# A change to a kernel

A Trainium2 kernel in raw Bass. Each change is traced through the code before it is run; then its result is given, and at the end why.

## The reference

~~~python
import numpy as np
import jax
import jax.numpy as jnp
def _softmax(x, axis=-1):
    return jax.nn.softmax(x, axis=axis)
def _gelu(x):
    return jax.nn.gelu(x, approximate=True)
def _silu(x):
    return jax.nn.silu(x)
def _sigmoid(x):
    return jax.nn.sigmoid(x)
def _layernorm(x, axis=-1, eps=1e-05):
    m = jnp.mean(x, axis=axis, keepdims=True)
    v = jnp.var(x, axis=axis, keepdims=True)
    return (x - m) / jnp.sqrt(v + eps)
def _scatter_add(tgt, idx, src, axis=0):
    return tgt.at[idx].add(src)
def _segment_sum(src, seg, n):
    return jax.ops.segment_sum(src, seg, n)
kernel_name = 'mk_recurrent_d1_jaxref_r8_88a42d'
def setup_inputs(seed: int=0):
    np.random.seed(seed)
    _w = jnp.asarray
    def _L0_attn_setup():
        import jax, jax.numpy as jnp
        import numpy as np
        B, S, M = (1, 256, 256)
        H, HKV, D = (32, 8, 64)
        SW = 128
        WAVELENGTH = 150000.0
        SCALE = D ** (-0.25)
        NEG = -1000000000.0
        def _cos_sin(seq_len, dtype):
            half = D // 2
            inv_freq = 1.0 / WAVELENGTH ** (jnp.arange(half, dtype=jnp.float32) * 2.0 / D)
            t = jnp.arange(seq_len, dtype=jnp.float32)
            freqs = t[:, None] * inv_freq[None, :]
            return (jnp.cos(freqs)[None, :, None, :].astype(dtype), jnp.sin(freqs)[None, :, None, :].astype(dtype))
        def _interleaved_rope(x, cos, sin):
            x_even = x[..., ::2]
            x_odd = x[..., 1::2]
            first = x_even * cos - x_odd * sin
            second = x_odd * cos + x_even * sin
            return jnp.stack([first, second], axis=-1).reshape(x.shape)
        key = jax.random.key(seed)
        ks = jax.random.split(key, 8)
        return {'hidden_states': jax.random.normal(ks[0], (B, S, M), jnp.float32), 'Wq': jax.random.normal(ks[1], (M, H, D), jnp.float32) * 0.02, 'bq': jnp.zeros((H, D), jnp.float32), 'Wk': jax.random.normal(ks[2], (M, HKV, D), jnp.float32) * 0.02, 'bk': jnp.zeros((HKV, D), jnp.float32), 'Wv': jax.random.normal(ks[3], (M, HKV, D), jnp.float32) * 0.02, 'bv': jnp.zeros((HKV, D), jnp.float32), 'Wo': jax.random.normal(ks[4], (H, D, M), jnp.float32) * 0.02, 'bo': jnp.zeros((M,), jnp.float32), 'sinks': jax.random.normal(ks[5], (H,), jnp.float32)}
    _L0_attn_in = _L0_attn_setup()
    def _L0_ffn_setup():
        import jax, jax.numpy as jnp
        import numpy as np
        FP8_MAX = 448.0
        SCALE_EPS = 1e-07
        key = jax.random.key(seed)
        k1, k2, k3 = jax.random.split(key, 3)
        in_f, out_f = (256, 256)
        x = jax.random.normal(k1, (4, 512, in_f), dtype=jnp.float32)
        w_fp32 = jax.random.normal(k2, (out_f, in_f), dtype=jnp.float32) * (1.0 / np.sqrt(in_f))
        weight = w_fp32.astype(jnp.float8_e4m3fn).astype(jnp.float32)
        weight_scale = jnp.ones((), dtype=jnp.float32)
        bound = 1.0 / np.sqrt(in_f)
        bias = jax.random.uniform(k3, (out_f,), dtype=jnp.float32, minval=-bound, maxval=bound)
        return {'x': x, 'weight': weight, 'weight_scale': weight_scale, 'bias': bias}
    _L0_ffn_in = _L0_ffn_setup()
    _d = {'L0_attn_hidden_states': _L0_attn_in['hidden_states'], 'L0_attn_Wq': _L0_attn_in['Wq'], 'L0_attn_bq': _L0_attn_in['bq'], 'L0_attn_Wk': _L0_attn_in['Wk'], 'L0_attn_bk': _L0_attn_in['bk'], 'L0_attn_Wv': _L0_attn_in['Wv'], 'L0_attn_bv': _L0_attn_in['bv'], 'L0_attn_Wo': _L0_attn_in['Wo'], 'L0_attn_bo': _L0_attn_in['bo'], 'L0_attn_sinks': _L0_attn_in['sinks'], 'L0_ffn_weight': _L0_ffn_in['weight'], 'L0_ffn_weight_scale': _L0_ffn_in['weight_scale'], 'L0_ffn_bias': _L0_ffn_in['bias']}
    _x0 = _d['L0_attn_hidden_states']
    _d['L0_attn_hidden_states'] = jax.random.normal(jax.random.fold_in(jax.random.key(seed), 1), (8, 512, 256), dtype=_x0.dtype)
    del _x0
    return _d
def reference(L0_attn_hidden_states, L0_attn_Wq, L0_attn_bq, L0_attn_Wk, L0_attn_bk, L0_attn_Wv, L0_attn_bv, L0_attn_Wo, L0_attn_bo, L0_attn_sinks, L0_ffn_weight, L0_ffn_weight_scale, L0_ffn_bias):
    def _L0_attn_ref(hidden_states, Wq, bq, Wk, bk, Wv, bv, Wo, bo, sinks):
        import jax, jax.numpy as jnp
        import numpy as np
        B, S, M = (1, 256, 256)
        H, HKV, D = (32, 8, 64)
        SW = 128
        WAVELENGTH = 150000.0
        SCALE = D ** (-0.25)
        NEG = -1000000000.0
        def _cos_sin(seq_len, dtype):
            half = D // 2
            inv_freq = 1.0 / WAVELENGTH ** (jnp.arange(half, dtype=jnp.float32) * 2.0 / D)
            t = jnp.arange(seq_len, dtype=jnp.float32)
            freqs = t[:, None] * inv_freq[None, :]
            return (jnp.cos(freqs)[None, :, None, :].astype(dtype), jnp.sin(freqs)[None, :, None, :].astype(dtype))
        def _interleaved_rope(x, cos, sin):
            x_even = x[..., ::2]
            x_odd = x[..., 1::2]
            first = x_even * cos - x_odd * sin
            second = x_odd * cos + x_even * sin
            return jnp.stack([first, second], axis=-1).reshape(x.shape)
        b, s, _ = hidden_states.shape
        groups = H // HKV
        q = jnp.einsum('bqm,muh->bquh', hidden_states, Wq) + bq
        k = jnp.einsum('bkm,mvh->bkvh', hidden_states, Wk) + bk
        v = jnp.einsum('bkm,mvh->bkvh', hidden_states, Wv) + bv
        cos, sin = _cos_sin(s, hidden_states.dtype)
        q = _interleaved_rope(q, cos, sin) * SCALE
        k = _interleaved_rope(k, cos, sin) * SCALE
        k = jnp.repeat(k, groups, axis=2)
        v = jnp.repeat(v, groups, axis=2)
        scores = jnp.einsum('bquh,bkuh->buqk', q, k)
        pos = jnp.arange(s)
        sw_mask = jnp.abs(pos[:, None] - pos[None, :]) <= SW
        scores = jnp.where(sw_mask[None, None, :, :], scores, NEG)
        sink_logits = jnp.broadcast_to(sinks[None, :, None, None], (b, H, s, 1))
        combined = jnp.concatenate([scores, sink_logits], axis=-1)
        probs = jax.nn.softmax(combined.astype(jnp.float32), axis=-1)
        attn = probs[..., :-1].astype(hidden_states.dtype)
        out = jnp.einsum('buqk,bkuh->bquh', attn, v)
        return jnp.einsum('bquh,uhm->bqm', out, Wo) + bo
    def _L0_ffn_ref(x, weight, weight_scale, bias):
        import jax, jax.numpy as jnp
        import numpy as np
        FP8_MAX = 448.0
        SCALE_EPS = 1e-07
        scale = jnp.maximum(jnp.max(jnp.abs(x)) / FP8_MAX, SCALE_EPS)
        x_q = (x / scale).astype(jnp.float8_e4m3fn).astype(jnp.float32)
        w = weight * weight_scale
        out = jnp.einsum('bsi,oi->bso', x_q, w) + bias
        return out
    x = L0_attn_hidden_states
    xn = _layernorm(x, axis=-1)
    s = _L0_attn_ref(xn, L0_attn_Wq, L0_attn_bq, L0_attn_Wk, L0_attn_bk, L0_attn_Wv, L0_attn_bv, L0_attn_Wo, L0_attn_bo, L0_attn_sinks)
    g = _silu(_L0_ffn_ref(xn, L0_ffn_weight, L0_ffn_weight_scale, L0_ffn_bias))
    x = x + s * g
    return x
_drawn_inputs = setup_inputs
def setup_inputs(seed=0):
    import zlib
    import numpy as np
    out = dict(_drawn_inputs(seed))
    spreads = {'L0_attn_bq': (0.0, 0.8),
     'L0_attn_bk': (0.0, 0.8),
     'L0_attn_bv': (0.0, 0.1),
     'L0_attn_bo': (0.0, 0.1)}
    factors = {'L0_attn_Wq': 2.981, 'L0_attn_Wk': 2.863, 'L0_attn_sinks': 8.0, 'L0_ffn_bias': 64.0}
    for name, (base, spread) in spreads.items():
        noise = np.random.default_rng([zlib.crc32(name.encode()), seed]).standard_normal(out[name].shape)
        drawn = base * np.exp(spread * noise) if base else spread * noise
        out[name] = jnp.asarray(drawn.astype(out[name].dtype))
    for name, factor in factors.items():
        out[name] = (out[name] * factor).astype(out[name].dtype)
    return out
~~~

## The kernel

This version passes the check below. Parts that the changes do not touch are left out, as marked.

~~~python
from contextlib import ExitStack
import numpy as np
import concourse.bass as bass
import concourse.mybir as mybir
F32 = mybir.dt.float32
F32R = mybir.dt.float32r
BF16 = mybir.dt.bfloat16
U32 = mybir.dt.uint32
ALU = mybir.AluOpType
ACT = mybir.ActivationFunctionType
AX = mybir.AxisListType
P = 128
BATCH, SEQ, M = 8, 512, 256
HEADS, KV, D = 32, 8, 64
GROUP = HEADS // KV
TILES = SEQ // P
KT = M // P
QW = GROUP * D
ROT = QW + D
PW = ROT + D
HW = 2 * D + 2
QKW = GROUP * HW + 3 * D
DV = D + 1
WINDOW = 128
WAVELENGTH = 150000.0
SCALE = D ** -0.25
LN_EPS = 1e-5
FP8_MAX, SCALE_EPS = 448.0, 1e-7
MASKED = -1e30
LOWEST = -3e38
EXPONENT_BITS = 0x7F800000
FP8_MIN_NORMAL = 2.0 ** -6
ROUND_TO_4_BITS = 1.5 * 2.0 ** 20
NP = 6
SIGMOID_LOWEST = -87.0
CHUNK = 1536
W_CHUNKS, O_CHUNKS = 2 * KT, 4
N_CHUNKS = W_CHUNKS + O_CHUNKS + 1
BLOCKS = [[k for k in (t - 1, t + 1, t) if 0 <= k < TILES] for t in range(TILES)]
FIRST = [sum(len(b) for b in BLOCKS[:t]) for t in range(TILES + 1)]
CUT = [sum(len(b) - 1 for b in BLOCKS[:t]) for t in range(TILES + 1)]
NB, NCUT = FIRST[-1], CUT[-1]
def at(eng, sem, per, step, k):
    if isinstance(step, int) and per * step + k <= 0:
        return
    eng.wait_ge(sem, step * per + k)
def stand_apart(eng, passed):
    eng.sem_inc(passed, 1)
def back(step, q, n):
    return (step, q - n) if q >= n else (step - 1, q - n + TILES)
def of_group(tensor, group, width):
    return tensor[:, group * width:(group + 1) * width] if isinstance(group, int) else \
        tensor[:, bass.ds(group * width, width)]
def filling(k, q):
    return (k + 2) * TILES + q if k is not None and k < 0 else None
def run_steps(eng, step, first):
# ... lines 57 to 59 left out
    with eng.Fori(0, BATCH) as n:
        for k in (0, 1):
            step(n * KV + k, k, (k + 2, k + 1, k, (k - 1) % KV), n, k)
        with eng.Fori(1, KV // 2 - 1) as pair:
            for k in (0, 1):
                g = pair * 2 + k
                step(n * KV + g, k, (g + 2, g + 1, g, g - 1), n, k + 2, pair - 1)
        for k in (KV - 2, KV - 1):
            step(n * KV + k, k % 2, ((k + 2) % KV, (k + 1) % KV, k, k - 1), n, k)
def gated_window_attention(nc, x, w_qkv, b_qkv, w_o, b_o, sinks, w_ffn, w_scale, b_ffn, rope_cos, rope_sin, out):
    x_t = x.rearrange("b (t p) m -> b p t m", p=P)
    out_t = out.rearrange("b (t p) m -> b p t m", p=P)
    with ExitStack() as ctx:
        def sb(name, shape, dt):
            return ctx.enter_context(nc.sbuf_tensor(name, shape, dt))
        w_hi = sb("w_hi", [P, KT, KV * PW], F32R)
        w_lo = sb("w_lo", [P, KT, KV * PW], F32R)
        wo_hi = sb("wo_hi", [P, KV * KT * M], F32R)
        wo_lo = sb("wo_lo", [P, KV * KT * M], F32R)
        ffn_hi = sb("ffn_hi", [P, KT * M], F32R)
        ffn_lo = sb("ffn_lo", [P, KT * M], F32R)
        bias = sb("bias", [P, KV * PW], F32)
        ffn_bias = sb("ffn_bias", [P, M], F32)
        bo_row = sb("bo_row", [1, 2 * M], F32)
        cos = sb("cos", [P, TILES, D], F32)
        sin = sb("sin", [P, TILES, D], F32)
        neg_sink = sb("neg_sink", [P, HEADS], F32)
        scale_w = sb("scale_w", [P, 1], F32)
        ident = sb("ident", [P, P], F32)
        ident_r = sb("ident_r", [P, P], F32R)
        ident_b = sb("ident_b", [P, P], BF16)
        ones = sb("ones", [1, P], F32)
        mask = sb("mask", [P, 3 * P], F32)
        eps = sb("eps", [P, TILES], F32)
        minus_half = sb("minus_half", [P, TILES], F32)
        x_in = sb("x_in", [P, TILES, M], F32)
# ... lines 96 to 102 left out
        ffn_e = sb("ffn_e", [P, 2, M], F32)
# ... lines 104 to 131 left out
        oT_hi = sb("oT_hi", [P, 2, KT * P], F32R)
        oT_lo = sb("oT_lo", [P, 2, KT * P], F32R)
        def bank(name):
            return ctx.enter_context(nc.psum_tensor(name, [P, 512], F32))
# ... lines 136 to 138 left out
        acc = [bank(f"acc{i}") for i in range(2)]
        pv = pv_bank[:, 0:GROUP * DV].rearrange("p (h d) -> p h d", h=GROUP)
        def sem(name):
            return ctx.enter_context(nc.semaphore(name))
# ... lines 143 to 169 left out
        s_ffn_z = sem("ffn_z")
        s_ffn_clamped = sem("ffn_clamped")
        s_ffn_exp = sem("ffn_exp")
        s_ffn_sum = sem("ffn_sum")
        s_ffn_inverse = sem("ffn_inverse")
        s_gate_done = sem("gate_done")
        s_xT_pe = sem("xT_pe")
        s_xT_hi_done = sem("xT_hi_done")
        s_xT_lo_done = sem("xT_lo_done")
        s_xqT_pe = sem("xqT_pe")
        s_xqT_done = sem("xqT_done")
        s_fin_read = sem("fin_read")
        s_fin_done = sem("fin_done")
        s_proj_pe = sem("proj_pe")
        s_proj_done = sem("proj_done")
        s_turn_self = sem("turn_self")
        s_turned_done = sem("turned_done")
        s_hi_done = sem("hi_done")
        s_lo_done = sem("lo_done")
        s_v_new_done = sem("v_new_done")
        s_v_ready = sem("v_ready")
        s_qfull_pe = sem("qfull_pe")
        s_qfull_done = sem("qfull_done")
        s_kT_pe = sem("kT_pe")
        s_kT_done = sem("kT_done")
# ... lines 195 to 207 left out
        s_norm_done = sem("norm_done")
        s_oT_pe = sem("oT_pe")
        s_oT_hi_done = sem("oT_hi_done")
        s_oT_lo_done = sem("oT_lo_done")
        s_wo_pe = sem("wo_pe")
        s_dve_passed = sem("dve_passed")
        s_pool_passed = sem("pool_passed")
        s_sp_passed = sem("sp_passed")
        stage_in = [ctx.enter_context(nc.semaphore(f"stage_in{j}")) for j in range(2)]
        block = ctx.enter_context(nc.Block())
        consts = [(scale_w[:, :], w_scale.partition_broadcast(P)), (neg_sink[:, :], sinks.partition_broadcast(P)),
                  (cos[:, :, :], rope_cos), (sin[:, :, :], rope_sin), (ffn_bias[:, :], b_ffn.partition_broadcast(P)),
                  (bo_row[0:1, 0:M], b_o.rearrange("(a m) -> a m", a=1)),
                  (bo_row[0:1, M:2 * M], b_o.rearrange("(a m) -> a m", a=1)),
                  (bias[:, :], b_qkv.partition_broadcast(P))]
        half = KV * PW // 2
        chunks = [(w_qkv[k, :, j * half:(j + 1) * half], w_hi[:, k, j * half:(j + 1) * half],
                   w_lo[:, k, j * half:(j + 1) * half]) for k in range(KT) for j in range(2)]
        chunks.append((w_ffn, ffn_hi[:, :], ffn_lo[:, :]))
        wide = KV * KT * M // O_CHUNKS
        chunks += [(w_o[:, j * wide:(j + 1) * wide], wo_hi[:, j * wide:(j + 1) * wide],
                    wo_lo[:, j * wide:(j + 1) * wide]) for j in range(O_CHUNKS)]
        FFN_CHUNK = W_CHUNKS
        def staged(n):
            width = chunks[n][1].shape[-1]
            return stage[:, (n % 2) * CHUNK:(n % 2) * CHUNK + width]
        @block.sync
        def _(sp):
            def load_x(n):
                if n >= 2:
                    sp.wait_ge(s_ln_done, n - 1)
                buf, got = (x_in, s_x_got) if n % 2 == 0 else (gate, s_x_odd_got)
                sp.dma_start(buf[:, :, :], x_t[n % BATCH]).then_inc(got, 16)
            def load_chunk(n):
                if n >= 2:
                    sp.wait_ge(s_w_lo_done, n - 1)
                sp.dma_start(staged(n), chunks[n][0]).then_inc(stage_in[n % 2], 16)
            load_x(0)
            load_chunk(0)
            load_chunk(1)
            for dst, src in consts:
                sp.dma_start(dst, src).then_inc(s_const_in, 16)
            load_x(1)
            for n in range(2, W_CHUNKS + 1):
                load_chunk(n)
            load_x(2)
            load_chunk(W_CHUNKS + 1)
            for n in range(3, BATCH + 1):
                load_x(n)
                if n + W_CHUNKS - 1 < N_CHUNKS:
                    load_chunk(n + W_CHUNKS - 1)
            sp.wait_ge(s_xq_done, 2)
            sp.dma_start(x_in[:, :, :], x_t[1]).then_inc(s_x_got, 16)
            def result(n, j, x_b, out_b):
                sp.dma_start(x_res[:, :, :], x_b[:, 2 * j:2 * j + 2, :]).then_inc(s_res_got, 16)
                sp.wait_ge(s_fin_done, n * 2 + (j + 1))
                if out_b is not None:
                    sp.dma_start(out_b[:, 2 * j:2 * j + 2, :], x_res[:, :, :]).then_inc(s_out_put, 16)
                    sp.wait_ge(s_out_put, n * 32 + (16 * j - 16))
                    if not isinstance(n, int):
                        stand_apart(sp, s_sp_passed)
            result(0, 0, x_t[0], None)
            result(0, 1, x_t[0], None)
            sp.wait_ge(s_xq_done, 4)
            sp.dma_start(x_in[:, :, :], x_t[2]).then_inc(s_x_got, 16)
            with sp.Fori(1, BATCH - 2) as n:
                for j in range(2):
                    result(n, j, x_t[bass.ds(n - 1, 1)][0], out_t[bass.ds(n - 1, 1)][0])
                sp.wait_ge(s_xq_done, n * 2 + 4)
                sp.dma_start(x_in[:, :, :], x_t[bass.ds(n + 2, 1)][0]).then_inc(s_x_got, 16)
            for n in range(BATCH - 2, BATCH + 1):
                for j in range(2):
                    result(n, j, x_t[n - 1], out_t[n - 1])
                if n == BATCH - 2:
                    sp.wait_ge(s_xq_done, 2 * BATCH)
                    sp.dma_start(x_in[:, :, :], x_t[0]).then_inc(s_x_got, 16)
            sp.wait_ge(s_x_got, 16 * (BATCH // 2 + BATCH + 1))
        @block.gpsimd
        def _(pool):
# ... lines 287 to 290 left out
            nc.gpsimd.memset(v[:, :, :, :], 1.0).then_inc(s_id_memset, 1)
            nc.gpsimd.memset(ones[:, :], 1.0).then_inc(s_ones_ready, 1)
            nc.gpsimd.memset(o_norm[:, :, :], 0.0).then_inc(s_norm_done, TILES - 1)
            nc.gpsimd.memset(sink_exp[:, :, :, :], 1.0).then_inc(s_sink_done, TILES)
            nc.gpsimd.memset(oT_hi[:, :, :].bitcast(F32), 0.0).then_inc(s_oT_hi_done, TILES - 2)
            nc.gpsimd.memset(oT_lo[:, :, :].bitcast(F32), 0.0).then_inc(s_oT_lo_done, TILES - 2)
            pool.sem_inc(s_cut_done, NCUT)
            pool.wait_ge(s_id_memset, 5)
            nc.gpsimd.affine_select(out=ident[:, :], in_=ident[:, :], compare_op=ALU.not_equal, fill=1.0, base=0,
                                    pattern=[[-1, P]], channel_multiplier=1).then_inc(s_id_ready, 1)
# ... lines 301 to 304 left out
            def rstd_of(n):
                pool.wait_ge(s_ln_stat, n + 1)
                nc.gpsimd.tensor_tensor(var_eps[:, :], moments[:, :, 1], eps[:, :], ALU.add).then_inc(s_ln_eps, 1)
                pool.wait_ge(s_ln_eps, n + 1)
                nc.gpsimd.tensor_tensor(rstd[:, :], var_eps[:, :], minus_half[:, :], ALU.pow).then_inc(s_ln_rstd, 1)
            def turn(a, q):
# ... lines 311 to 314 left out
                x_qk = proj[:, slot, 0:ROT]
                cos_q = cos[:, q, :].rearrange("p (a d) -> p a d", a=1).broadcast_to([P, GROUP + 1, D])
                sin_q = sin[:, q, :].rearrange("p (a i t) -> p a i t", a=1, t=2) \
                    .broadcast_to([P, GROUP + 1, D // 2, 2])
                nc.gpsimd.tensor_tensor(turned[:, slot, :].rearrange("p (h d) -> p h d", d=D),
                                        x_qk.rearrange("p (h d) -> p h d", d=D), cos_q, ALU.mult) \
                    .then_inc(s_turn_self, 1)
                nc.gpsimd.tensor_tensor(turn_s[:, :].rearrange("p (h i t) -> p h i t", i=D // 2, t=2),
                                        x_qk.rearrange("p (h i t) -> p h i t", i=D // 2, t=2)[:, :, :, ::-1],
                                        sin_q, ALU.mult).then_inc(s_turn_self, 1)
                at(pool, s_turn_self, 2 * TILES, a, 2 * q + 2)
                nc.gpsimd.tensor_tensor(turned[:, slot, :], turned[:, slot, :], turn_s[:, :], ALU.add) \
                    .then_inc(s_turned_done, 1)
            def split_lo(a, q, par):
                at(pool, s_hi_done, 2 * TILES, a, 2 * q + 2)
                parts = qk_parts[:, par, q, 0:(GROUP + 1) * HW].rearrange("p (h w) -> p h w", w=HW)
                nc.gpsimd.tensor_tensor(parts[:, :, 0:D], turned[:, q % 2, :].rearrange("p (h d) -> p h d", d=D),
                                        parts[:, :, D:2 * D].bitcast(F32), ALU.subtract).then_inc(s_lo_done, 1)
            def finish(n, j):
                pool.wait_ge(s_fin_read, n * 2 + (j + 1))
                pool.wait_ge(s_res_got, n * 32 + (16 * j + 16))
                nc.gpsimd.tensor_tensor(x_res[:, :, :], x_res[:, :, :], gate[:, 2 * j:2 * j + 2, :], ALU.add) \
                    .then_inc(s_fin_done, 1)
            def cut(c, q):
                for n, k in enumerate(BLOCKS[q]):
                    if k == q:
                        continue
                    at(pool, s_exp_done, NB, c + 1, FIRST[q] + n + 1)
                    sign = 1 if k > q else -1
                    pr = prob[:, q % 2 * 3 + n, :].rearrange("p (h n) -> p h n", h=GROUP)
                    stand_apart(pool, s_pool_passed)
                    nc.gpsimd.affine_select(out=pr, in_=pr, compare_op=ALU.is_ge, fill=0.0, base=0,
                                            pattern=[[0, GROUP], [sign, P]], channel_multiplier=-sign) \
# ... lines 348 to 368 left out
        def _(act):
# ... lines 370 to 380 left out
            def x_high(n, k):
                act.wait_ge(s_xT_pe, n * KT + (k + 1))
                nc.scalar.activation(xT_hi[:, k, :], ring[2 - k][:, :], ACT.Copy).then_inc(s_xT_hi_done, 1)
            def xq_turned(n, k):
                act.wait_ge(s_xqT_pe, n * KT + (k + 1))
                nc.scalar.activation(xqT[:, k, :], ring[2][:, :], ACT.Copy).then_inc(s_xqT_done, 1)
            def scale_x(n):
                act.wait_ge(s_xn_done, n + (BATCH + 1))
                nc.scalar.activation(x_in[:, :, :], xn[:, :, :], ACT.Copy, scale=inv_scale[:, 0:1]) \
                    .then_inc(s_x_scaled, 1)
            def ffn_exp(b, j):
                act.wait_ge(s_ffn_clamped, b * 2 + j + 1)
                nc.scalar.activation(ffn_e[:, :, :], ffn_e[:, :, :], ACT.Exp, scale=-1.0) \
                    .then_inc(s_ffn_exp, 1)
            def exps(c, q, n):
                at(act, s_score_pe, NB, c, FIRST[q] + n + 1)
                nc.scalar.activation(prob[:, q % 2 * 3 + n, :], score[(FIRST[q] + n) % 2][:, :], ACT.Exp) \
                    .then_inc(s_exp_done, 1)
            def q_full(b, q):
                at(act, s_qfull_pe, TILES, b, q + 1)
                nc.scalar.activation(qT_full[:, q, :], ring[0][:, :], ACT.Copy).then_inc(s_qfull_done, 1)
# ... lines 402 to 407 left out
            def q_high(b, q, par):
                at(act, s_qhigh_pe, TILES, b, q + 1)
                nc.scalar.activation(qT_high[0:D + 2, q, :], ring[2][0:D + 2, :], ACT.Copy).then_inc(s_qhigh_done, 1)
                nc.scalar.activation(sink_exp[:, par, q, :], sink_arg[:, q, :], ACT.Exp).then_inc(s_sink_done, 1)
# ... lines 412 to 418 left out
            def v_aside(a, q):
                at(act, s_v_ready, 1, a, 0)
                nc.scalar.activation(v_new[:, q, :], proj[:, q % 2, ROT:PW], ACT.Copy).then_inc(s_v_new_done, 1)
            def keep_v(b, par):
                at(act, s_v_new_done, TILES, b, TILES)
                at(act, s_pv_pe, TILES, b - 1, TILES)
                nc.scalar.activation(v[:, par, :, 0:D], v_new[:, :, :], ACT.Copy).then_inc(s_v_ready, 1)
            def o_high(c, q):
                at(act, s_oT_pe, TILES, c + 1, q + 1)
                nc.scalar.activation(oT_hi[:, q % 2, :], ring[2][:, 0:KT * P], ACT.Copy).then_inc(s_oT_hi_done, 1)
            def step(it, par, groups, n=None, k=None, half=None):
                _, b, c, _ = groups
# ... lines 431 to 475 left out
            def first():
                act.wait_ge(s_inv_ready, 1)
                scale_x(0)
                for k in range(KT):
                    xq_turned(0, k)
# ... lines 481 to 484 left out
        def _(dve):
            def statistics(n, buf, tiles):
                for t in tiles:
                    nc.vector.bn_stats(stats[:, t, :], buf[:, t, :]).then_inc(s_ln_bn, 1)
            def moments_of(n):
                at(dve, s_xn_done, 1, n, 0)
                for t in range(TILES):
                    at(dve, s_ln_bn, TILES, n, t + 1)
                    stand_apart(dve, s_dve_passed)
                    last = nc.vector.bn_aggr(moments[:, t, :], stats[:, t, :])
                last.then_inc(s_ln_stat, 1)
            def normalise(n, buf, tiles):
                at(dve, s_ln_rstd, 1, n, 1)
                at(dve, s_xqT_pe, KT, n - (BATCH + 1), KT)
                for t in tiles:
                    last = nc.vector.tensor_scalar(xn[:, t, :], buf[:, t, :], moments[:, t, 0:1], rstd[:, t:t + 1],
                                                   ALU.subtract, ALU.mult)
                if TILES - 1 in tiles:
                    last.then_inc(s_xn_done, 1)
            nc.vector.memset(kT_low[D:D + 32, :, :].bitcast(F32), 1.0).then_inc(s_ones_ready, 1)
            def measure(n):
                dve.wait_ge(s_xn_done, n + 1)
                nc.vector.tensor_reduce(absmax[:, n:n + 1], xn[:, :, :], AX.XY, ALU.max,
                                        apply_absolute_value=True).then_inc(s_ln_done, 1)
            def chunk_low(n):
                dve.wait_ge(s_w_hi_done, n + 1)
                _, hi, lo = chunks[n]
                nc.vector.tensor_tensor(lo, staged(n), hi.bitcast(F32), ALU.subtract).then_inc(s_w_lo_done, 1)
# ... lines 513 to 522 left out
            def quantise(n, j):
                val, big = x_in[:, 2 * j:2 * j + 2, :], ffn_e[:, :, :]
                at(dve, s_quant_self, 6, n, 3 * j + 2)
                nc.vector.tensor_tensor(val, val, big, ALU.add).then_inc(s_quant_self, 1)
                at(dve, s_quant_self, 6, n, 3 * j + 3)
                nc.vector.tensor_tensor(xq[:, 2 * j:2 * j + 2, :], val, big, ALU.subtract).then_inc(s_xq_done, 1)
            def x_low(n, k):
                at(dve, s_xT_hi_done, KT, n, k + 1)
                nc.vector.tensor_tensor(xT_lo[:, k, :], ring[2 - k][:, :], xT_hi[:, k, :].bitcast(F32),
                                        ALU.subtract).then_inc(s_xT_lo_done, 1)
            def ffn_bias_on(b, j):
                dve.wait_ge(s_fin_done, b * 2 + (j + 1))
                dve.wait_ge(s_ffn_pe, b * 2 + (j + 1))
                nc.vector.tensor_tensor(gate[:, 2 * j:2 * j + 2, :],
                                        ring[2][:, :].rearrange("p (t m) -> p t m", t=2),
                                        ffn_bias[:, :].rearrange("p (a m) -> p a m", a=1)
                                        .broadcast_to([P, 2, M]), ALU.add).then_inc(s_ffn_z, 1)
            def ffn_clamp(b, j):
                dve.wait_ge(s_ffn_z, b * 2 + 2)
                dve.wait_ge(s_xq_done, b * 2 + 2)
                dve.wait_ge(s_gate_done, b * 2 + j + 2)
                nc.vector.tensor_scalar(ffn_e[:, :, :], gate[:, bass.ds(j * 2, 2), :], SIGMOID_LOWEST, None,
                                        ALU.max).then_inc(s_ffn_clamped, 1)
            def ffn_one_more(b, j):
                dve.wait_ge(s_ffn_exp, b * 2 + j + 1)
                nc.vector.tensor_scalar(ffn_e[:, :, :], ffn_e[:, :, :], 1.0, None, ALU.add).then_inc(s_ffn_sum, 1)
            def ffn_invert(b, j, part):
                if part == 0:
                    dve.wait_ge(s_ffn_sum, b * 2 + j + 1)
                e = ffn_e[:, part // 2, part % 2 * P:(part % 2 + 1) * P]
                nc.vector.reciprocal(e, e).then_inc(s_ffn_inverse, 1)
            def ffn_gate(b, j):
                dve.wait_ge(s_ffn_inverse, b * 8 + j * 4 + 4)
                pair = gate[:, bass.ds(j * 2, 2), :]
                nc.vector.tensor_tensor(pair, pair, ffn_e[:, :, :], ALU.mult).then_inc(s_gate_done, 1)
            def gated(n, j):
                if j == 0:
                    dve.wait_ge(s_gate_done, n * 2 + 2)
                dve.wait_ge(s_wo_pe, n * (TILES * KV) + (2 + 2 * j))
                pair = gate[:, 2 * j:2 * j + 2, :]
                nc.vector.tensor_tensor(pair, acc[j][:, :].rearrange("p (t m) -> p t m", t=2), pair, ALU.mult) \
                    .then_inc(s_fin_read, 1)
            def projected(a, g, q):
                at(dve, s_proj_pe, TILES, a, q + 1)
                at(dve, s_turned_done, TILES, a, q - 1)
                at(dve, s_v_new_done, TILES, a, q - 1)
                nc.vector.tensor_tensor(proj[:, q % 2, :], ring[1][:, 0:PW], of_group(bias, g, PW), ALU.add) \
                    .then_inc(s_proj_done, 1)
            def maximum(b, q, h):
                if h == 0:
                    at(dve, s_neg_done, TILES, b, q)
                at(dve, s_max_pe, TILES * GROUP, b, GROUP * q + h + 1)
                k0 = max(q - 1, 0)
                cols = (min(q + 1, TILES - 1) - k0 + 1) * P
                m0 = (k0 - q + 1) * P
                stand_apart(dve, s_dve_passed)
                nc.vector.tensor_tensor_reduce(junk[:, h % 2, 0:cols], ring[h % 2][:, 0:cols], mask[:, m0:m0 + cols],
                                               1.0, LOWEST, ALU.add, ALU.max, row_max[:, h:h + 1]) \
                    .then_inc(s_max_done, 1)
            def negated(b, g, q, par):
                at(dve, s_max_done, TILES * GROUP, b, GROUP * (q + 1))
                at(dve, s_sink_done, TILES, b, q + 1)
                n_s = of_group(neg_sink, g, GROUP)
                nc.vector.tensor_scalar(neg_max[:, :], row_max[:, :], -1.0, None, ALU.mult).then_inc(s_small_self, 1)
                at(dve, s_small_self, 2 * TILES, b, 2 * q + 1)
                nc.vector.tensor_tensor(neg_max[:, :], neg_max[:, :], n_s, ALU.min).then_inc(s_small_self, 1)
                at(dve, s_small_self, 2 * TILES, b, 2 * q + 2)
                parts = qk_parts[:, par, q, 0:GROUP * HW].rearrange("p (h w) -> p h w", w=HW)
                nc.vector.tensor_copy(parts[:, :, 2 * D], neg_max[:, :]).then_inc(s_mh_done, 1)
                nc.vector.tensor_tensor(sink_arg[:, q, :], neg_max[:, :], n_s, ALU.subtract)
                at(dve, s_mh_done, TILES, b, q + 1)
                nc.vector.tensor_tensor(parts[:, :, 2 * D + 1], neg_max[:, :], parts[:, :, 2 * D].bitcast(F32),
                                        ALU.subtract).then_inc(s_neg_done, 1)
            def normalised(c, q, par):
# ... lines 597 to 603 left out
                nc.vector.tensor_tensor(o_norm[:, :, :], pv[:, :, 0:D],
                                        rden[:, :].rearrange("p (h a) -> p h a", a=1).broadcast_to([P, GROUP, D]),
                                        ALU.mult).then_inc(s_norm_done, 1)
            def o_low(c, q):
                at(dve, s_oT_hi_done, TILES, c + 1, q + 1)
                nc.vector.tensor_tensor(oT_lo[:, q % 2, :], ring[2][:, 0:KT * P], oT_hi[:, q % 2, :].bitcast(F32),
                                        ALU.subtract).then_inc(s_oT_lo_done, 1)
            def largest():
                dve.wait_ge(s_ln_done, BATCH)
                nc.vector.tensor_reduce(amax[:, :], absmax[:, :], AX.X, ALU.max).then_inc(s_amax_done, 1)
                dve.wait_ge(s_amax_pe, 1)
                nc.vector.tensor_reduce(scale_row[:, 0:1], ring[0][0:1, 0:P], AX.X, ALU.max).then_inc(s_amax_self, 1)
                dve.wait_ge(s_amax_self, 1)
                nc.vector.tensor_scalar(scale_row[:, 1:2], scale_row[:, 0:1], 1.0 / FP8_MAX, SCALE_EPS, ALU.mult,
                                        ALU.max).then_inc(s_amax_self, 1)
                dve.wait_ge(s_amax_self, 2)
                nc.vector.reciprocal(scale_row[:, 2:3], scale_row[:, 1:2]).then_inc(s_amax_self, 1)
                dve.wait_ge(s_scale_pe, 1)
                nc.vector.tensor_copy(inv_scale[:, :], ring[1][:, 0:1]).then_inc(s_inv_ready, 1)
            def beside(n, k, q, half):
                fill = filling(k, q)
                if fill is not None:
                    m = fill + 2
                    if m <= BATCH:
                        buf, got = (x_in, s_x_got) if m % 2 == 0 else (gate, s_x_odd_got)
                        dve.wait_ge(got, 16 * (m // 2 + 1))
                        statistics(m, buf, range(TILES))
                        moments_of(m)
                        if m > 2:
                            measure(m - 1)
                    else:
                        largest()
                elif (k, q) == (0, 0):
                    dve.wait_ge(s_x_got, n * 16 + 16 * (BATCH // 2 + 2))
                    statistics(n + (BATCH + 1), x_in, (0, 1))
                elif (k, q) == (0, 1):
                    gated(n, 0)
                    statistics(n + (BATCH + 1), x_in, (2, 3))
                elif (k, q) == (0, 2):
                    moments_of(n + (BATCH + 1))
                elif (k, q) == (0, 3):
                    gated(n, 1)
                    normalise(n + (BATCH + 1), x_in, (0, 1))
                elif (k, q) == (1, 0):
                    normalise(n + (BATCH + 1), x_in, (2, 3))
                elif (k, q) == (1, 2):
                    ffn_bias_on(n, 0)
                elif (k, q) == (1, 3):
                    ffn_bias_on(n, 1)
                elif (k, q) == (KV - 2, 0):
                    x_low(n + 1, 0)
                    x_low(n + 1, 1)
                elif (k, q) == (2, 0):
                    ffn_clamp(n, half)
                elif (k, q) == (2, 2):
                    ffn_one_more(n, half)
                elif k in (2, 3) and 3 <= (k - 2) * TILES + q <= 6:
                    ffn_invert(n, half, (k - 2) * TILES + q - 3)
                elif (k, q) == (3, 3):
                    ffn_gate(n, half)
                elif (k, q) in ((KV - 2, 2), (KV - 1, 0)):
                    exponents(n + 1, k - (KV - 2))
                elif (k, q) in ((KV - 2, 3), (KV - 1, 1)):
                    quantise(n + 1, k - (KV - 2))
            def step(it, par, groups, n=None, k=None, half=None):
                a, b, c, _ = groups
                for q in range(TILES):
                    b_group = b if q >= 1 else c
                    beside(n, k, q, half)
                    projected(it + 2, a, q)
                    b_step, b_tile = back(it + 1, q, 1)
                    if b_group is not None:
                        for h in range(GROUP):
                            maximum(b_step, b_tile, h)
                    if c is not None:
                        o_low(*back(it, q, 2))
                    if b_group is not None:
                        negated(b_step, b_group, b_tile, 1 - par if q >= 1 else par)
                    if c is not None:
                        normalised(*back(it, q, 1), par if q >= 1 else 1 - par)
                    fill = filling(k, q)
                    if fill is not None and fill + 2 <= BATCH:
                        dve.wait_ge(s_ln_done, fill + 2)
                        normalise(fill + 2, x_in if fill % 2 == 0 else gate, range(TILES))
                    if fill is not None and W_CHUNKS + fill < N_CHUNKS:
                        chunk_low(W_CHUNKS + fill)
            dve.sem_inc(s_norm_self, 2 * (TILES - 1))
# ... lines 691 to 707 left out
            dve.wait_ge(s_const_in, 16 * len(consts))
            nc.vector.tensor_scalar(neg_sink[:, :], neg_sink[:, :], -1.0, None, ALU.mult).then_inc(s_sink_negated, 1)
            dve.wait_ge(s_sink_negated, 1)
            def first():
                for j in range(2):
                    exponents(0, j)
                    quantise(0, j)
            run_steps(dve, step, first)
            o_low(*back(BATCH * KV, 0, 2))
            normalised(BATCH * KV - 1, TILES - 1, (BATCH * KV - 1) % 2)
            gated(BATCH, 0)
            o_low(*back(BATCH * KV, 1, 2))
            gated(BATCH, 1)
        @block.tensor
        def _(pe):
            def start_acc(n, j):
                if n is not None:
                    pe.wait_ge(s_fin_read, n * 2 + (j + 1))
                nc.tensor.matmul(acc[j][:, :], ones[:, :], bo_row[:, :], start=True, stop=True,
                                 skip_group_check=True)
            def ring2_read(it, q):
                at(pe, s_oT_lo_done, TILES, it + 1, q - 2)
            def turn_x(n, k):
                for t in range(TILES):
                    last = nc.tensor.transpose(ring[2 - k][:, t * P:(t + 1) * P], xn[:, t, k * P:(k + 1) * P],
                                               ident[:, :])
                last.then_inc(s_xT_pe, 1)
            def turn_xq(n, k):
                for t in range(TILES):
                    last = nc.tensor.matmul(ring[2][:, t * P:(t + 1) * P], xq[:, t, k * P:(k + 1) * P],
                                            ident_b[:, :], start=True, stop=True)
                last.then_inc(s_xqT_pe, 1)
            def ffn(b, j):
                pe.wait_ge(s_xqT_done, b * KT + KT)
                for t in range(2):
                    tile = 2 * j + t
                    for k in range(KT):
                        for part in (ffn_hi, ffn_lo):
                            last = nc.tensor.matmul(ring[2][:, t * M:(t + 1) * M], xqT[:, k, tile * P:(tile + 1) * P],
                                                    part[:, k * M:(k + 1) * M], start=(k == 0 and part is ffn_hi),
                                                    stop=(k == KT - 1 and part is ffn_lo))
                last.then_inc(s_ffn_pe, 1)
# ... lines 750 to 781 left out
            def score_rows(b, q, h, par, it, now):
# ... lines 783 to 792 left out
                nc.tensor.matmul(ring[h % 2][:, 0:cols], qT_full[:, q, h * P:(h + 1) * P],
                                 kT_high[:, par, k0 * P:k0 * P + cols], start=True, stop=True).then_inc(s_max_pe, 1)
            def scores(c, q, n, par):
                k, blk = BLOCKS[q][n], FIRST[q] + n
# ... lines 797 to 803 left out
                nc.tensor.matmul(score[blk % 2][:, :], kT_low[0:D + 2, par, k * P:(k + 1) * P],
                                 qT_high[0:D + 2, q, :], start=False, stop=True).then_inc(s_score_pe, 1)
            def weigh(c, q, h, par):
                if h == 0:
# ... lines 808 to 812 left out
                for n, k in enumerate(BLOCKS[q]):
                    last = nc.tensor.matmul(pv[:, h, :], prob[:, q % 2 * 3 + n, h * P:(h + 1) * P],
                                            v[:, par, k, :], start=(n == 0), stop=(n == len(BLOCKS[q]) - 1))
                if h == GROUP - 1:
                    last.then_inc(s_pv_pe, 1)
            def turn_o(c, q):
                at(pe, s_norm_done, TILES, c + 1, q + 1)
                o_flat = o_norm[:, :, :].rearrange("p h d -> p (h d)")
                for k in range(KT):
                    last = nc.tensor.transpose(ring[2][:, k * P:(k + 1) * P], o_flat[:, k * P:(k + 1) * P],
                                               ident[:, :])
                last.then_inc(s_oT_pe, 1)
            def out_project(c, g, q):
                at(pe, s_oT_lo_done, TILES, c + 1, q + 1)
                for k in range(KT):
                    for left, right in ((oT_hi, wo_hi), (oT_hi, wo_lo), (oT_lo, wo_hi)):
                        w_g = right[:, (g * KT + k) * M:(g * KT + k + 1) * M] if isinstance(g, int) else \
                            right[:, bass.ds(g * (KT * M) + k * M, M)]
                        last = nc.tensor.matmul(acc[q // 2][:, (q % 2) * M:(q % 2 + 1) * M],
                                                left[:, q % 2, k * P:(k + 1) * P], w_g, start=False, stop=True,
                                                skip_group_check=True)
                last.then_inc(s_wo_pe, 1)
            def largest():
                pe.wait_ge(s_amax_done, 1)
                pe.wait_ge(s_max_done, TILES * GROUP - 2 * GROUP)
                nc.tensor.transpose(ring[0][0:1, 0:P], amax[:, :], ident[:, :]).then_inc(s_amax_pe, 1)
                pe.wait_ge(s_amax_self, 3)
                nc.tensor.matmul(ring[1][:, 0:1], ones[:, :], scale_row[:, 2:3], start=True, stop=True) \
                    .then_inc(s_scale_pe, 1)
            def beside(n, k, q):
                if filling(k, q) == BATCH - 1:
                    largest()
                elif (k, q) == (0, 3):
                    start_acc(n, 0)
                elif (k, q) == (1, 0):
                    start_acc(n, 1)
                elif k == 1 and q >= 2:
                    ring2_read(n * KV + k, q)
                    ffn(n, q - 2)
                elif (k, q) == (KV - 2, 0):
                    pe.wait_ge(s_xn_done, n + (BATCH + 2))
                    ring2_read(n * KV + k, q)
                    turn_x(n + 1, 0)
                    at(pe, s_max_done, TILES * GROUP, n * KV + k, TILES * GROUP - GROUP)
                    turn_x(n + 1, 1)
                elif k == KV - 1 and q >= 2:
                    pe.wait_ge(s_xq_done, n * 2 + 4)
                    ring2_read(n * KV + k, q)
                    turn_xq(n + 1, q - 2)
            def step(it, par, groups, n=None, k=None, half=None):
                a, b, c, before = groups
                with_c = c is not None
                for q in range(TILES):
                    with_b1 = (b if q >= 1 else c) is not None
                    with_b2 = (b if q >= 2 else c) is not None
                    b1, b1_par = back(it + 1, q, 1), 1 - par if q >= 1 else par
                    b2, b2_par = back(it + 1, q, 2), 1 - par if q >= 2 else par
# ... lines 870 to 899 left out
                    def high_half():
# ... lines 901 to 906 left out
                        elif q == 1:
                            at(pe, s_kT_done, 2, it + 1, 2)
                        else:
                            ring2_read(it, q)
                            if not with_c or q == 0:
# ... lines 912 to 914 left out
                    def row(h):
                        if with_b1:
                            score_rows(*b1, h, b1_par, it, q)
                    def weighed(h):
                        if with_c:
                            weigh(*c1, h, c1_par)
                    def heads_turn():
                        if with_c:
                            at(pe, s_qhigh_done, TILES, it + 1, q - 1)
                            turn_o(*back(it, q, 2))
                    def outwards():
                        if with_c:
                            c3, c3_tile = back(it, q, 3)
                            out_project(c3, c if q == 3 else before, c3_tile)
                    if new_x:
                        row(0)
                        weighed(0)
                        weighed(1)
                        projection()
                        high_half()
                        weighed(2)
                        weighed(3)
                        row(1)
                        heads_turn()
                        row(2)
                        outwards()
                        row(3)
                    elif q == 0:
                        high_half()
                        row(0)
# ... lines 945 to 953 left out
                    elif q == 1:
# ... lines 955 to 964 left out
                        outwards()
                    else:
                        high_half()
                        row(0)
# ... lines 969 to 971 left out
                        heads_turn()
                        row(2)
                        weighed(2)
                        row(3)
                        weighed(3)
                        outwards()
            pe.wait_ge(s_id_ready, 5)
            pe.wait_ge(s_ones_ready, 2)
            pe.wait_ge(s_xn_done, 1)
            turn_x(0, 0)
            turn_x(0, 1)
            pe.wait_ge(s_const_in, 16 * len(consts))
            start_acc(None, 0)
            start_acc(None, 1)
            pe.wait_ge(s_xT_lo_done, KT)
            pe.wait_ge(s_w_lo_done, W_CHUNKS)
            pe.sem_inc(s_pv_pe, TILES - 1)
            pe.sem_inc(s_oT_pe, TILES - 2)
            pe.sem_inc(s_wo_pe, TILES - 3)
            def first():
                pe.wait_ge(s_xq_done, 2)
                pe.wait_ge(s_qhigh_done, 2)
                turn_xq(0, 0)
                pe.wait_ge(s_xqT_done, 1)
                turn_xq(0, 1)
                pe.wait_ge(s_xqT_done, KT)
                pe.wait_ge(s_w_lo_done, N_CHUNKS)
            run_steps(pe, step, first)
            END = BATCH * KV
# ... lines 1001 to 1009 left out
def kernel(L0_attn_hidden_states, L0_attn_Wq, L0_attn_bq, L0_attn_Wk, L0_attn_bk, L0_attn_Wv, L0_attn_bv, L0_attn_Wo,
# ... lines 1011 to 1013 left out
    def host(a):
        return np.asarray(a)
# ... lines 1016 to 1032 left out
    args = [nc.dram_tensor(n, a.shape, mybir.dt.from_np(a.dtype), kind="ExternalInput").ap()
            for n, a in arrays.items()]
    out = nc.dram_tensor("out", (BATCH, SEQ, M), F32, kind="ExternalOutput").ap()
# ... lines 1036 to 1039 left out
~~~

## The check

Each version is built for the chip and then run in the instruction-level simulator with its race detector on. The run must end, and the outputs must be finite and agree with the reference within bounds. A version can fail by a data race, a semaphore race, a deadlock, NaN or inf, wrong values, a read of memory that it has not written, or a refusal by the build. The simulator fills memory that was never written with NaN and refuses most reads of bytes that still belong to an earlier tile.

## Change 1, to the kernel above

~~~diff
--- before.py
+++ after.py
@@ -80,7 +80,7 @@
         ffn_lo = sb("ffn_lo", [P, KT * M], F32R)
         bias = sb("bias", [P, KV * PW], F32)
         ffn_bias = sb("ffn_bias", [P, M], F32)
-        bo_row = sb("bo_row", [1, 2 * M], F32)
+        out_bias = sb("out_bias", [P, M], F32)
         cos = sb("cos", [P, TILES, D], F32)
         sin = sb("sin", [P, TILES, D], F32)
         neg_sink = sb("neg_sink", [P, HEADS], F32)
@@ -179,6 +179,7 @@
         s_xqT_pe = sem("xqT_pe")
         s_xqT_done = sem("xqT_done")
         s_fin_read = sem("fin_read")
+        s_gated = sem("gated")
         s_fin_done = sem("fin_done")
         s_proj_pe = sem("proj_pe")
         s_proj_done = sem("proj_done")
@@ -217,8 +218,7 @@
         block = ctx.enter_context(nc.Block())
         consts = [(scale_w[:, :], w_scale.partition_broadcast(P)), (neg_sink[:, :], sinks.partition_broadcast(P)),
                   (cos[:, :, :], rope_cos), (sin[:, :, :], rope_sin), (ffn_bias[:, :], b_ffn.partition_broadcast(P)),
-                  (bo_row[0:1, 0:M], b_o.rearrange("(a m) -> a m", a=1)),
-                  (bo_row[0:1, M:2 * M], b_o.rearrange("(a m) -> a m", a=1)),
+                  (out_bias[:, :], b_o.partition_broadcast(P)),
                   (bias[:, :], b_qkv.partition_broadcast(P))]
         half = KV * PW // 2
         chunks = [(w_qkv[k, :, j * half:(j + 1) * half], w_hi[:, k, j * half:(j + 1) * half],
@@ -331,7 +331,7 @@
                 nc.gpsimd.tensor_tensor(parts[:, :, 0:D], turned[:, q % 2, :].rearrange("p (h d) -> p h d", d=D),
                                         parts[:, :, D:2 * D].bitcast(F32), ALU.subtract).then_inc(s_lo_done, 1)
             def finish(n, j):
-                pool.wait_ge(s_fin_read, n * 2 + (j + 1))
+                pool.wait_ge(s_gated, n * 2 + (j + 1))
                 pool.wait_ge(s_res_got, n * 32 + (16 * j + 16))
                 nc.gpsimd.tensor_tensor(x_res[:, :, :], x_res[:, :, :], gate[:, 2 * j:2 * j + 2, :], ALU.add) \
                     .then_inc(s_fin_done, 1)
@@ -560,8 +560,12 @@
                     dve.wait_ge(s_gate_done, n * 2 + 2)
                 dve.wait_ge(s_wo_pe, n * (TILES * KV) + (2 + 2 * j))
                 pair = gate[:, 2 * j:2 * j + 2, :]
-                nc.vector.tensor_tensor(pair, acc[j][:, :].rearrange("p (t m) -> p t m", t=2), pair, ALU.mult) \
-                    .then_inc(s_fin_read, 1)
+                sums = ffn_e[:, :, :]
+                nc.vector.tensor_tensor(sums, acc[j][:, :].rearrange("p (t m) -> p t m", t=2),
+                                        out_bias[:, :].rearrange("p (a m) -> p a m", a=1).broadcast_to([P, 2, M]),
+                                        ALU.add).then_inc(s_fin_read, 1)
+                dve.wait_ge(s_fin_read, n * 2 + j + 1)
+                nc.vector.tensor_tensor(pair, sums, pair, ALU.mult).then_inc(s_gated, 1)
             def projected(a, g, q):
                 at(dve, s_proj_pe, TILES, a, q + 1)
                 at(dve, s_turned_done, TILES, a, q - 1)
@@ -638,13 +642,14 @@
                     statistics(n + (BATCH + 1), x_in, (0, 1))
                 elif (k, q) == (0, 1):
                     gated(n, 0)
+                elif (k, q) == (0, 2):
                     statistics(n + (BATCH + 1), x_in, (2, 3))
-                elif (k, q) == (0, 2):
                     moments_of(n + (BATCH + 1))
                 elif (k, q) == (0, 3):
                     gated(n, 1)
+                elif (k, q) == (1, 0):
                     normalise(n + (BATCH + 1), x_in, (0, 1))
-                elif (k, q) == (1, 0):
+                elif (k, q) == (1, 1):
                     normalise(n + (BATCH + 1), x_in, (2, 3))
                 elif (k, q) == (1, 2):
                     ffn_bias_on(n, 0)
@@ -672,10 +677,12 @@
                     beside(n, k, q, half)
                     projected(it + 2, a, q)
                     b_step, b_tile = back(it + 1, q, 1)
-                    if b_group is not None:
-                        for h in range(GROUP):
+                    for h in range(GROUP):
+                        if c is not None and h == GROUP - 1 and q != 1:
+                            o_low(*back(it, q, 2))
+                        if b_group is not None:
                             maximum(b_step, b_tile, h)
-                    if c is not None:
+                    if c is not None and q == 1:
                         o_low(*back(it, q, 2))
                     if b_group is not None:
                         negated(b_step, b_group, b_tile, 1 - par if q >= 1 else par)
@@ -720,11 +727,6 @@
             gated(BATCH, 1)
         @block.tensor
         def _(pe):
-            def start_acc(n, j):
-                if n is not None:
-                    pe.wait_ge(s_fin_read, n * 2 + (j + 1))
-                nc.tensor.matmul(acc[j][:, :], ones[:, :], bo_row[:, :], start=True, stop=True,
-                                 skip_group_check=True)
             def ring2_read(it, q):
                 at(pe, s_oT_lo_done, TILES, it + 1, q - 2)
             def turn_x(n, k):
@@ -822,14 +824,15 @@
                     last = nc.tensor.transpose(ring[2][:, k * P:(k + 1) * P], o_flat[:, k * P:(k + 1) * P],
                                                ident[:, :])
                 last.then_inc(s_oT_pe, 1)
-            def out_project(c, g, q):
+            def out_project(c, g, q, fresh=False):
                 at(pe, s_oT_lo_done, TILES, c + 1, q + 1)
                 for k in range(KT):
                     for left, right in ((oT_hi, wo_hi), (oT_hi, wo_lo), (oT_lo, wo_hi)):
                         w_g = right[:, (g * KT + k) * M:(g * KT + k + 1) * M] if isinstance(g, int) else \
                             right[:, bass.ds(g * (KT * M) + k * M, M)]
                         last = nc.tensor.matmul(acc[q // 2][:, (q % 2) * M:(q % 2 + 1) * M],
-                                                left[:, q % 2, k * P:(k + 1) * P], w_g, start=False, stop=True,
+                                                left[:, q % 2, k * P:(k + 1) * P], w_g,
+                                                start=fresh and k == 0 and left is oT_hi and right is wo_hi, stop=True,
                                                 skip_group_check=True)
                 last.then_inc(s_wo_pe, 1)
             def largest():
@@ -842,10 +845,6 @@
             def beside(n, k, q):
                 if filling(k, q) == BATCH - 1:
                     largest()
-                elif (k, q) == (0, 3):
-                    start_acc(n, 0)
-                elif (k, q) == (1, 0):
-                    start_acc(n, 1)
                 elif k == 1 and q >= 2:
                     ring2_read(n * KV + k, q)
                     ffn(n, q - 2)
@@ -925,7 +924,10 @@
                     def outwards():
                         if with_c:
                             c3, c3_tile = back(it, q, 3)
-                            out_project(c3, c if q == 3 else before, c3_tile)
+                            fresh = (k, q) in ((0, 3), (1, 0), (1, 1), (1, 2))
+                            if (k, q) in ((0, 3), (1, 1)):
+                                pe.wait_ge(s_fin_read, n * 2 + 1 + k)
+                            out_project(c3, c if q == 3 else before, c3_tile, fresh)
                     if new_x:
                         row(0)
                         weighed(0)
@@ -981,8 +983,9 @@
             turn_x(0, 0)
             turn_x(0, 1)
             pe.wait_ge(s_const_in, 16 * len(consts))
-            start_acc(None, 0)
-            start_acc(None, 1)
+            for j in range(2):
+                nc.tensor.matmul(acc[j][:, :], ones[:, :], bias[0:1, 0:2 * M], start=True, stop=True,
+                                 skip_group_check=True)
             pe.wait_ge(s_xT_lo_done, KT)
             pe.wait_ge(s_w_lo_done, W_CHUNKS)
             pe.sem_inc(s_pv_pe, TILES - 1)
~~~

### Trace

1. The hunks, in order.
- `bo_row` [1, 512] becomes `out_bias` [128, 256] F32, and `consts` loads it with one broadcast DMA. New semaphore `s_gated`.
- Pool `finish` waits on `s_gated` in place of `s_fin_read`.
- DVE `gated` becomes two instructions: `acc[j]` + `out_bias` into `ffn_e` (increments `s_fin_read`), then a multiply into `gate` (increments `s_gated`).
- DVE `beside`: `statistics` (2, 3) moves to (0,2), `normalise` to (1,0) and (1,1).
- DVE `step`: `o_low` moves in front of `maximum` h=3 when q != 1.
- PE: `start_acc` is removed with its wait on `s_fin_read`. `out_project` gains `fresh`, and `outwards` gains the wait. The prologue seeds `acc` from `bias`.

2. Operands and space. `bo_row` and `out_bias` take 2048 and 1024 bytes per partition, so SBUF shrinks. The new add has one PSUM input, `acc[j]`, in the same form as `ffn_bias_on`. The multiply has two SBUF inputs from partition 0. `len(consts)` falls from 8 to 7 and the printed waits use `16 * len(consts)`; DVE passes that wait before `run_steps`, so `out_bias` has landed. The seed reads `bias[0:1, 0:512]` F32 against F32 `ones` after PE's own wait, 512 columns, one bank, finite data.

3. Which tile is `fresh`? `back(it, q, 3)` gives tile 0 of the current step at q=3, and tiles 1, 2, 3 of the previous step at q=0, 1, 2. So (0,3) is group 0 tile 0, (1,0) tile 1, (1,1) tile 2, (1,2) tile 3. These are the first contributions of batch n to each region: `acc[0][:, 0:256]`, `acc[0][:, 256:512]`, `acc[1][:, 0:256]`, `acc[1][:, 256:512]`. The inner loop passes `k + 2`, so only k = 0, 1 match. The choice of tiles is right.

4. Do two starts in one bank disturb each other? The Trainium skill, "PSUM — Partial Sum Buffer", states that a first matmul clears the written-bits of the whole 2 KiB bank on the quadrants it writes, leaving the data, and that a later matmul without the flag overwrites where the bit is clear. Bank `acc[0]` in PE order, any batch n:
- (0,3): tile 0, `start=True` on the first of six matmuls. Bank bits cleared, columns 0:256 set, five more accumulate. Group 0's term stands in 0:256.
- (1,0): tile 1, `fresh` true, `start=True`. All bits of the bank are cleared again, columns 0:256 included; 256:512 are set and accumulate.
- (1,3): group 1 tile 0, `fresh` false. Its first matmul (`oT_hi`, `wo_hi`, k=0) finds the bits of 0:256 clear and overwrites. Group 0's term for tile 0 is lost.
- `acc[1]` repeats this: (1,1) starts tile 2, (1,2) starts tile 3 and clears tile 2's bits, (2,1) overwrites 0:256.
All outputs cover 128 partitions, so all four quadrants are hit. `skip_group_check=True` stays on these matmuls. Tiles 0 and 2 of every batch then sum seven of eight groups: 256 of the 2048 contraction terms are missing from s, which is multiplied by a gate whose bias was scaled by 64. The values are finite and wrong in half the rows.

5. PE against DVE on `acc`. The old waits were `s_fin_read >= 2n+1` and `2n+2`. New: at (0,3), `n*2+1+0`, met by the add of `gated(n, 0)`, which is the only reader of `acc[0]`; at (1,1), `n*2+2`, met by the add of `gated(n, 1)`. For n=0: 1 and 2; n=3: 7 and 8; n=7: 15 and 16. The write at (1,0) goes to `acc[0]` and follows PE's wait at (0,3). The add's own wait on `s_wo_pe` is unchanged: with 1 added up front, n=0 reaches 2 after (0,0) (tile 1) and 4 after (0,2) (tile 3). Both banks are ordered.

6. `gate` and Pool. `s_gated` rises once per `gated`, to 2n+j+1, which is what `finish` asks. It comes from the multiply, the writer of `gate`. `ffn_bias_on` still waits on `s_fin_done`, so the chain multiply, `finish`, next write of `gate` holds. The final `gated(8, 0)` and `gated(8, 1)` bring both counters to 17 and 18.

7. `ffn_e` as scratch. The multiply reads `sums` after `dve.wait_ge(s_fin_read, n*2+j+1)`, on the add's completion. Does the add overwrite a live value? Users per batch on DVE: `gated` at (0,1) and (0,3), clamp to `ffn_gate` at k = 2..5, `exponents`/`quantise` for n+1 at (6,2) to (7,1). None overlaps in program order. ACT's `ffn_exp` finished before `ffn_one_more` of the previous batch passed its wait.
- The add of `gated(n, 1)` overwrites what the multiply of `gated(n, 0)` read, on the same engine, with no wait on `s_gated` between them. In between lie `moments_of` and `negated`, whose waits on `s_ln_bn` and `s_max_done` are met by later DVE instructions.
- The add of `gated(n, 0)` follows `quantise(n, 1)`'s read of `big` by several q steps with similar waits.
- In the epilogue `gated(8, 0)`, `o_low`, `gated(8, 1)` stand close together: multiply reads `ffn_e`, `o_low` runs, the add writes `ffn_e`. The waits are on `s_oT_hi_done` and `s_wo_pe`. PE's last `out_project` is left out (lines 1001 to 1009); by its printed body it waits on that `o_low`'s `s_oT_lo_done`, a DVE increment issued after the multiply. The Trainium skill, same page, calls the Vector queue strict FIFO. A report here is possible but comes after all eight batches.
`exponents` is left out.

8. Moved `statistics` and `normalise`. `moments_of` waits on `s_ln_bn` per tile: tiles 0, 1 at (0,0), tiles 2, 3 now directly before, four increments as before. `normalise` waits on `s_ln_rstd`, which Pool's `rstd_of` raises after `s_ln_stat` from (0,2), unchanged. `s_xn_done` now rises at (1,1), one q later. PE needs `n + 10` only at (6,0). ACT's `scale_x` waits on it; its position in ACT's `step` is left out, so whether ACT blocks before work that DVE needs by (1,1) cannot be settled from the printed lines.

9. Moved `o_low`. It now stands before `maximum` h=3 and needs `s_oT_hi_done`, hence PE's `turn_o` for this q. A cycle needs PE to wait on `s_max_done` of h=3 before `heads_turn`. In the printed branches the order is `heads_turn()`, `row(2)`, then `row(3)`: `turn_o` precedes both rows, and rows 0 and 1 can depend only on earlier maxima. The q=1 branch is left out and keeps the old position. Conversely `row(3)` reuses `ring[1]` after `maximum` h=1, which DVE issues before `o_low`. The count stays one `o_low` per q when `c is not None`. In the printed orders no cycle forms.

10. Weighing. The waits on `acc`, `gate` and `out_bias` close with printed lines. The same-engine reuse of `ffn_e` and the later `s_xn_done` leave a small chance of a race or hang that the omitted lines decide. The cleared written-bits of step 4 occur on every schedule and every batch, raise no error, and the simulator follows those bits. The run should end with finite outputs whose tiles 0 and 2 lack group 0's share of the output projection, and the comparison should reject them.

Verdict before the run: it gives wrong values (chance of passing: 5 in 100).

### Result

The version gave wrong values.

~~~text
output 0 (8, 512, 256): relative error 1.383e-01 (under 2e-2 is asked for); farthest at (0, 41, 41): -149.65272521972656 for -247.67800903320312
~~~

## Trying a fix

Step 4 found this fault. The message's farthest element, (0, 41, 41), has row 41 of batch 0, so it lies in tile 0, whose group 0 term the start at (1, 0) exposes to overwriting; relative error 1.383e-01 exceeds 2e-2. Only the first start in each bank may stay.

~~~diff
--- before.py
+++ after.py
@@ -925,5 +925,5 @@
                         if with_c:
                             c3, c3_tile = back(it, q, 3)
-                            fresh = (k, q) in ((0, 3), (1, 0), (1, 1), (1, 2))
+                            fresh = (k, q) in ((0, 3), (1, 1))
                             if (k, q) in ((0, 3), (1, 1)):
                                 pe.wait_ge(s_fin_read, n * 2 + 1 + k)
~~~

The starts at (0, 3) and (1, 1) clear a whole bank each. At (1, 0) and (1, 2) the first matmul finds columns 256:512 clear, overwrites the old batch and sets them; the other half keeps its bits, so all eight groups add up. No wait or count changes. The message named no race or hang, so the reuse of `ffn_e` probably holds; a smaller numeric fault hidden behind this one is the remaining risk. Chance of passing: 94 in 100.

The patched version passed the check.

The pass confirms that one start per bank in each batch cures the wrong values; the patched version was not run on a chip. The patch adds no wait and gives up nothing of the change: `out_bias`, the two-part `gated` and the removal of `start_acc` stay. The seed loop in the prologue already starts each `acc` bank once, so no other printed place needs mending. The moved `o_low` and `normalise` were not tested alone.

## Why change 1 failed

The deciding rule is in the Trainium skill, "PSUM — Partial Sum Buffer": a starting matmul clears the written-bits of the whole 2 KiB bank on the quadrants it writes, and a later matmul without the flag overwrites where the bit is clear. Before the change `start_acc` protected these lines: one start over all 512 columns, then `start=False` in every `out_project`. The page reports the behaviour as measured on trn2 with no error raised, so a chip would give wrong values too (not run).

The trace in hindsight. Step 4 decided it, with the right cause; its order of steps and its 256 of 2048 recount correctly.

Step 7 says "clamp to `ffn_gate` at k = 2..5"; in DVE's `beside`, `k` takes only 2 and 3 there, for groups 2 to 5. Its "several q steps" between `quantise(n, 1)` and the add of `gated(n, 0)` does not hold for batch 0: there `first` issues `quantise(0, 1)` after the filling steps, because it needs the scale from `largest`, so only the work of (0, 0) lies between. Step 9 names the q=1 branch alone as left out; the `q == 0` branch's `heads_turn` and the opening lines of `score_rows` are left out too, so its no-cycle finding rested partly on unseen lines. Step 5's `s_wo_pe` counts assumed the left-out start of `run_steps`.

Both runs ended with no race or hang reported, which settles the doubts of steps 7 to 9 for the simulator only. The patched version keeps the `ffn_e` reuse, the later `normalise` and the moved `o_low`.

To carry over. Where several accumulating regions share a PSUM bank, list in issue order every start that falls in the bank, and check that none lands between the first and the last matmul of another region in that bank and quadrant. A start before another region's first matmul does no harm: it leaves that region's bits clear, so the first matmul there overwrites without a start of its own.
